# Moving the first-graph preparation of the scaled second weight and the beta bias row into the graph body of a hand-synchronised two-layer hypergraph convolution

A Trainium2 kernel in raw Bass, reviewed for correctness before it was run.

## The reference

~~~python
import numpy as np
import jax
import jax.numpy as jnp
def _softmax(x, axis=-1):
    return jax.nn.softmax(x, axis=axis)
def _gelu(x):
    return jax.nn.gelu(x, approximate=True)
def _silu(x):
    return jax.nn.silu(x)
def _sigmoid(x):
    return jax.nn.sigmoid(x)
def _layernorm(x, axis=-1, eps=1e-05):
    m = jnp.mean(x, axis=axis, keepdims=True)
    v = jnp.var(x, axis=axis, keepdims=True)
    return (x - m) / jnp.sqrt(v + eps)
def _scatter_add(tgt, idx, src, axis=0):
    return tgt.at[idx].add(src)
def _segment_sum(src, seg, n):
    return jax.ops.segment_sum(src, seg, n)
kernel_name = 'mk_adj_resnorm_d1_adj_r2_25e19c'
def setup_inputs(seed: int=0):
    np.random.seed(seed)
    _w = jnp.asarray
    def _rec_inputs():
        import jax
        import jax.numpy as jnp
        _gk = jax.random.key(seed)
        x = 7.22e-05 + 1 * jax.random.normal(jax.random.fold_in(_gk, 1), (8, 1024, 256), jnp.float32)
        _a = jax.random.bernoulli(jax.random.fold_in(_gk, 2), 0.015625, (8, 1024, 1024))
        _a = jnp.logical_or(_a, jnp.swapaxes(_a, -1, -2))
        _a = jnp.logical_or(_a, jnp.eye(1024, dtype=bool))
        _af = _a.astype(jnp.float32)
        _af = _af * jax.random.uniform(jax.random.fold_in(_gk, 3), (8, 1024, 1024), jnp.float32, 0.05, 1)
        adj = _af
        return (x, adj)
    x, adj = _rec_inputs()
    def _L0_gnn_setup():
        import jax, jax.numpy as jnp
        import numpy as np
        EPS_LN = 1e-05
        def hypergraph_conv(x, adj, W, b):
            N, C, _ = adj.shape
            H = (adj != 0).astype(x.dtype)
            w = adj.reshape(N, -1)[:, :C]
            xw = jnp.einsum('ncd,hd->nch', x, W)
            Dn = jnp.einsum('nce,ne->nc', H, w)
            Dn = jnp.where(Dn > 0, 1.0 / Dn, 0.0)
            Be = H.sum(axis=1)
            Be = jnp.where(Be > 0, 1.0 / Be, 0.0)
            m = Be[:, :, None] * jnp.einsum('nce,nch->neh', H, xw)
            out = Dn[:, :, None] * jnp.einsum('nce,neh->nch', H, m)
            return out + b
        def layer_norm(x, g, b):
            mu = jnp.mean(x, axis=-1, keepdims=True)
            var = jnp.var(x, axis=-1, keepdims=True)
            return (x - mu) * jax.lax.rsqrt(var + EPS_LN) * g + b
        key = jax.random.key(seed)
        ks = jax.random.split(key, 4)
        N, C, Din, Dh, Dout = (16, 512, 256, 512, 256)
        x = jax.random.normal(ks[0], (N, C, Din), dtype=jnp.float32)
        adj = jax.random.uniform(ks[1], (N, C, C), dtype=jnp.float32, minval=0.1, maxval=1.0)
        W1 = jax.random.normal(ks[2], (Dh, Din), dtype=jnp.float32) * (1.0 / np.sqrt(Din))
        b1 = jnp.zeros((Dh,), dtype=jnp.float32)
        gamma = jnp.ones((Dh,), dtype=jnp.float32)
        beta = jnp.zeros((Dh,), dtype=jnp.float32)
        W2 = jax.random.normal(ks[3], (Dout, Dh), dtype=jnp.float32) * (1.0 / np.sqrt(Dh))
        b2 = jnp.zeros((Dout,), dtype=jnp.float32)
        return {'x': x, 'adj': adj, 'W1': W1, 'b1': b1, 'gamma': gamma, 'beta': beta, 'W2': W2, 'b2': b2}
    _L0_gnn_all = _L0_gnn_setup()
    _L0_gnn_in = {k: v for k, v in _L0_gnn_all.items() if k in ('W1', 'b1', 'gamma', 'beta', 'W2', 'b2')}
    del _L0_gnn_all
    return {'x': x, 'adj': adj, 'L0_gnn_W1': _L0_gnn_in['W1'], 'L0_gnn_b1': _L0_gnn_in['b1'], 'L0_gnn_gamma': _L0_gnn_in['gamma'], 'L0_gnn_beta': _L0_gnn_in['beta'], 'L0_gnn_W2': _L0_gnn_in['W2'], 'L0_gnn_b2': _L0_gnn_in['b2']}
def reference(x, adj, L0_gnn_W1, L0_gnn_b1, L0_gnn_gamma, L0_gnn_beta, L0_gnn_W2, L0_gnn_b2):
    import jax
    import jax.numpy as jnp
    def _L0_gnn_ref(x, adj, W1, b1, gamma, beta, W2, b2):
        import jax, jax.numpy as jnp
        import numpy as np
        EPS_LN = 1e-05
        def hypergraph_conv(x, adj, W, b):
            N, C, _ = adj.shape
            H = (adj != 0).astype(x.dtype)
            w = adj.reshape(N, -1)[:, :C]
            xw = jnp.einsum('ncd,hd->nch', x, W)
            Dn = jnp.einsum('nce,ne->nc', H, w)
            Dn = jnp.where(Dn > 0, 1.0 / Dn, 0.0)
            Be = H.sum(axis=1)
            Be = jnp.where(Be > 0, 1.0 / Be, 0.0)
            m = Be[:, :, None] * jnp.einsum('nce,nch->neh', H, xw)
            out = Dn[:, :, None] * jnp.einsum('nce,neh->nch', H, m)
            return out + b
        def layer_norm(x, g, b):
            mu = jnp.mean(x, axis=-1, keepdims=True)
            var = jnp.var(x, axis=-1, keepdims=True)
            return (x - mu) * jax.lax.rsqrt(var + EPS_LN) * g + b
        h = jax.nn.relu(hypergraph_conv(x, adj, W1, b1))
        h = layer_norm(h, gamma, beta)
        y = hypergraph_conv(h, adj, W2, b2)
        return y + x
    x = _layernorm(x + _L0_gnn_ref(x, adj, L0_gnn_W1, L0_gnn_b1, L0_gnn_gamma, L0_gnn_beta, L0_gnn_W2, L0_gnn_b2), axis=-1)
    return x
_drawn_inputs = setup_inputs
def setup_inputs(seed=0):
    import zlib
    import numpy as np
    out = dict(_drawn_inputs(seed))
    spreads = {'L0_gnn_b1': (0.0, 0.1),
     'L0_gnn_gamma': (1.0, 0.2),
     'L0_gnn_beta': (0.0, 0.1),
     'L0_gnn_b2': (0.0, 0.1)}
    factors = {}
    for name, (base, spread) in spreads.items():
        noise = np.random.default_rng([zlib.crc32(name.encode()), seed]).standard_normal(out[name].shape)
        drawn = base * np.exp(spread * noise) if base else spread * noise
        out[name] = jnp.asarray(drawn.astype(out[name].dtype))
    for name, factor in factors.items():
        out[name] = (out[name] * factor).astype(out[name].dtype)
    return out
~~~

## The kernel before

This version deadlocked:

~~~text
DeadlockException: Deadlock detected!
simulate(): machine quiescent with 62 timeline(s) still parked — deadlock:
  core 0 I-1000: parked on DeviceAcquire { device: Engine { engine: Pool, component: WAIT_STAGE }, role: OTHER, parts: DeviceParts { mask: 65535, mode: 0 } }
  core 0 I-1002: parked on DeviceAcquire { device: Engine { engine: Pool, component: WAIT_STAGE }, role: OTHER, parts: DeviceParts { mask: 65535, mode: 0 } }
  core 0 I-1004: parked on DeviceAcquire { device: Engine { engine: Pool, component: WAIT_STAGE }, role: OTHER, parts: DeviceParts { mask: 65535, mode: 0 } }
  core 0 I-1006: parked on DeviceAcquire { device: Engine { engine: Pool, component: WAIT_STAGE }, role: OTHER, parts: DeviceParts { mask: 65535, mode: 0 } }
  core 0 I-1008: parked on DeviceAcquire { device: Engine { engine: Pool, component: WAIT_STAGE }, role: OTHER, parts: DeviceParts { mask: 65535, mode: 0 } }
  core 0 I-1010: parked on DeviceAcquire { device: Engine { engine: Pool, component: ISSUE_QUEUE }, role: OTHER, parts: DeviceParts { mask: 65535, mode: 0 } }
  core 0 I-1393: parked on SemWait { wait: SyncWait { sync_type: semaphore, id: 116, ant_name: Some("bw_done"), wait_mode: sem_ge_imm, wait_value: Some(1), wait_reg: None }, receive_overhead_ns: 7 }
  core 0 I-1394: parked on DeviceAcquire { device: Engine { engine: DVE, component: WAIT_STAGE }, role: OTHER, parts: DeviceParts { mask: 65535, mode: 0 } }
[cut]
~~~

~~~python
from contextlib import ExitStack
import concourse.bass as bass
from concourse import mybir
P = 128
F32 = mybir.dt.float32
F32R = mybir.dt.float32r
BF16 = mybir.dt.bfloat16
ALU = mybir.AluOpType
ACT = mybir.ActivationFunctionType
EPS = 1e-5
SLOTS = 4
BANK = 512
T_LAG = 4
Q_LAG = 5
def graph_kernel(nc: bass.Bass, x, adj, w1t, b1, gamma, beta, w2t, b2, out):
    N, C, D = x.shape
    DH = w1t.shape[1]
    K = C // P
    DB = D // P
    HB = DH // P
    CH = C // BANK
    PAIRS = K // 2
    assert C == K * P and D * 2 == BANK and DH == BANK and K == 8 and SLOTS * 2 == K and N >= 3
    adj_rows = adj.rearrange("n (p k) e -> n p k e", k=K)
    x_rows = x.rearrange("n (p k) d -> n p k d", k=K)
    out_rows = out.rearrange("n (p k) d -> n p k d", k=K)
    with ExitStack() as ctx:
        def sb(name, shape, dt=F32):
            return ctx.enter_context(nc.sbuf_tensor(name, shape, dt))
        def sem(name):
            return ctx.enter_context(nc.semaphore(name))
        adj_sb = sb("adj_sb", [P, SLOTS, C])
        H = sb("H", [P, K, C], F32R)
        HT = sb("HT", [P, K, C], F32R)
        x_sb = sb("x_sb", [P, K, D])
        resid = sb("resid", [P, K, D])
        feat = sb("feat", [P, K, 2 * D], F32R)
        mid = sb("mid", [P, K, 2 * D], F32R)
        shared = nc.sbuf_base
        vT = sb("vT", [P, 2, DB, C], F32R)
        H16 = nc.alloc_sbuf_tensor_at("H16", [P, K, C], BF16, offset=shared)
        hid = sb("hid", [P, K, DH])
        hidT = sb("hidT", [P, 2, 2, HB, P], F32R)
        w1p = sb("w1p", [P, 2, DB, DH], F32R)
        w2p = sb("w2p", [P, HB, 2 * D], F32R)
        w_row = sb("w_row", [P, C])
        b1_row = sb("b1_row", [P, DH])
        b2_row = sb("b2_row", [P, D])
        bw_row = sb("bw_row", [P, D])
        ident = sb("ident", [P, P])
        ident16 = sb("ident16", [P, P], BF16)
        scaled_lo = sb("scaled_lo", [P, 2, D])
        add_lo = sb("add_lo", [P, 2, D])
        whole = sb("whole", [P, 2, D])
        y_sb = sb("y_sb", [P, 4, D])
        gcol = sb("gcol", [P, HB])
        bcol = sb("bcol", [P, HB])
        half = sb("half", [P, K])
        count = sb("count", [P, K])
        count1 = sb("count1", [P, K])
        binv = sb("binv", [P, K])
        dsum = sb("dsum", [P, K])
        dsafe = sb("dsafe", [P, K])
        drec = sb("drec", [P, K])
        dinv = sb("dinv", [P, K])
        stats = sb("stats", [P, K, 6])
        mv = sb("mv", [P, K, 2])
        veps = sb("veps", [P, K])
        rstd = sb("rstd", [P, K])
        stats2 = sb("stats2", [P, K, 6])
        mv2 = sb("mv2", [P, K, 2])
        veps2 = sb("veps2", [P, K])
        rstd2 = sb("rstd2", [P, K])
        banks = [ctx.enter_context(nc.psum_tensor(f"bank{i}", [P, BANK], F32)) for i in range(8)]
        w1_raw = resid[:, 0:4, :].rearrange("p a d -> p (a d)").rearrange("p (b h) -> p b h", b=DB)
        w2_raw = resid[:, 4:8, :]
        beta_cols = hid[:, 0, :].rearrange("p (b m) -> p b m", b=HB)
        ssum = hid[:, 0:K // 2, :].rearrange("p a (b d) -> p (a b) d", d=D)
        prod_junk = hid[:, 6:8, :].rearrange("p a h -> p (a h)")
        adj_in = [sem(f"adj_in{i}") for i in range(SLOTS)]
        x_in, w_in, weights_in = sem("x_in"), sem("w_in"), sem("weights_in")
        y_out = [sem(f"y_out{i}") for i in range(2)]
        ident_zero, ident_set, half_set = sem("ident_zero"), sem("ident_set"), sem("half_set")
        w_hi, w_lo, w2_scaled, beta_set = sem("w_hi"), sem("w_lo"), sem("w2_scaled"), sem("beta_set")
        bw_done, bw_set = sem("bw_done"), sem("bw_set")
        h16_set, h_even, h_odd = sem("h16_set"), sem("h_even"), sem("h_odd")
        ht_done, ht_set = sem("ht_done"), sem("ht_set")
        x_hi, x_lo, resid_set = sem("x_hi"), sem("x_lo"), sem("resid_set")
        count_set, binv_set = sem("count_set"), sem("binv_set")
        dsum_set, dsafe_set, drec_set, dinv_set = sem("dsum_set"), sem("dsafe_set"), sem("drec_set"), sem("dinv_set")
        u_done, v_done, z_done, tT_done = sem("u_done"), sem("v_done"), sem("z_done"), sem("tT_done")
        q_done, p_done, s_done = sem("q_done"), sem("p_done"), sem("s_done")
        u_scaled, u_whole, u_hi, u_lo = sem("u_scaled"), sem("u_whole"), sem("u_hi"), sem("u_lo")
        p_scaled, p_whole, p_hi, p_lo = sem("p_scaled"), sem("p_whole"), sem("p_hi"), sem("p_lo")
        v_hi, v_lo = sem("v_hi"), sem("v_lo")
        z_set, relu_set, bn_set, mv_set = sem("z_set"), sem("relu_set"), sem("bn_set"), sem("mv_set")
        veps_set, rstd_set, t_set = sem("veps_set"), sem("rstd_set"), sem("t_set")
        tT_hi, tT_lo = sem("tT_hi"), sem("tT_lo")
        q_copied, q_beta, q_whole, q_hi, q_lo = (sem("q_copied"), sem("q_beta"), sem("q_whole"),
                                                 sem("q_hi"), sem("q_lo"))
        s_scaled, s_resid, s_set = sem("s_scaled"), sem("s_resid"), sem("s_set")
        bn2_set, mv2_set, veps2_set, rstd2_set, y_set = (sem("bn2_set"), sem("mv2_set"),
                                                         sem("veps2_set"), sem("rstd2_set"), sem("y_set"))
        def over_graphs(eng, body):
            body(0, True, False)
            with eng.Fori(0, N - 2) as m:
                body(m + 1, False, False)
            body(N - 1, False, True)
        block = ctx.enter_context(nc.Block())
        @block.sync
        def _(sp):
            def load_adj(n, k):
                sp.dma_start(adj_sb[:, k % SLOTS, :], adj_rows[n, :, k, :]).then_inc(adj_in[k % SLOTS], 16)
            def store_result(n):
                for i in range(PAIRS):
                    sp.wait_ge(y_set, n * K + 2 * i + 2)
                    sp.dma_start(out_rows[n, :, 2 * i:2 * i + 2, :],
                                 y_sb[:, 2 * (i % 2):2 * (i % 2) + 2, :]).then_inc(y_out[i % 2], 16)
            for k in range(SLOTS):
                load_adj(0, k)
            sp.dma_start(x_sb[:], x_rows[0]).then_inc(x_in, 16)
            for k in range(SLOTS, K):
                sp.wait_ge(h16_set, k - SLOTS + 1)
                load_adj(0, k)
            def graph(n, first, last):
                if not last:
                    for k in range(SLOTS):
                        sp.wait_ge(h16_set, n * K + K - SLOTS + k + 1)
                        load_adj(n + 1, k)
                    sp.wait_ge(dsum_set, (n + 1) * K)
                    sp.dma_start(w_row[:], adj[n + 1, 0, :].partition_broadcast(P)).then_inc(w_in, 16)
                if not first:
                    store_result(n - 1)
                if not last:
                    for k in range(SLOTS, K):
                        sp.wait_ge(h16_set, (n + 1) * K + k - SLOTS + 1)
                        load_adj(n + 1, k)
                        if k == SLOTS + 1:
                            sp.wait_ge(resid_set, 2 * (n + 1))
                            sp.dma_start(x_sb[:], x_rows[n + 1]).then_inc(x_in, 16)
                else:
                    store_result(n)
            over_graphs(sp, graph)
            for i in range(2):
                sp.wait_ge(y_out[i], 16 * N * PAIRS // 2)
        @block.scalar
        def _(act):
            act.dma_start(w1_raw, w1t.rearrange("(b p) h -> p b h", p=P)).then_inc(weights_in, 16)
            act.dma_start(w2_raw, w2t.rearrange("(b p) d -> p b d", p=P)).then_inc(weights_in, 16)
            act.dma_start(w_row[:], adj[0, 0, :].partition_broadcast(P)).then_inc(w_in, 16)
            act.dma_start(b1_row[:], b1.partition_broadcast(P)).then_inc(weights_in, 16)
            act.dma_start(b2_row[:], b2.partition_broadcast(P)).then_inc(weights_in, 16)
            act.dma_start(gcol[:], gamma).then_inc(weights_in, 16)
            act.dma_start(bcol[:], beta).then_inc(weights_in, 16)
            def odd_h(n, k):
                act.wait_ge(h16_set, n * K + k + 1)
                nc.scalar.activation(H[:, k, :], H16[:, k, :], ACT.Copy).then_inc(h_odd, 1)
            def x_high(n, i):
                if i == 0:
                    act.wait_ge(x_in, 16 * (n + 1))
                nc.scalar.activation(feat[:, 2 * i:2 * i + 2, 0:D], x_sb[:, 2 * i:2 * i + 2, :],
                                     ACT.Copy).then_inc(x_hi, 1)
            for k in (1, 3):
                odd_h(0, k)
            for i in range(PAIRS):
                x_high(0, i)
            for k in (5, 7):
                odd_h(0, k)
            act.wait_ge(weights_in, 96)
            nc.scalar.activation(w1p[:, 0], w1_raw, ACT.Copy).then_inc(w_hi, 1)
            act.wait_ge(w2_scaled, HB)
            nc.scalar.activation(w2p[:, :, 0:D], w2_raw, ACT.Copy).then_inc(w_hi, 1)
            def graph(n, first, last):
                def store_ht(j):
                    act.wait_ge(ht_done, n * K + j + 1)
                    nc.scalar.activation(HT[:, j, :], banks[4 + j % 2][:, :].bitcast(BF16), ACT.Copy,
                                         accum_out=count[:, j:j + 1]).then_inc(ht_set, 1)
                if not first:
                    act.wait_ge(s_done, n * K)
                    act.wait_ge(binv_set, n * K)
                store_ht(0)
                store_ht(1)
                for j in range(K):
                    act.wait_ge(u_done, n * K + j + 1)
                    act.wait_ge(binv_set, n * K + j + 1)
                    if j >= 2:
                        act.wait_ge(u_whole, n * K + j - 1)
                    elif not first:
                        act.wait_ge(s_resid, n * K)
                    nc.scalar.activation(scaled_lo[:, j % 2, :], banks[6 + j % 2][:, D:2 * D], ACT.Copy,
                                         scale=binv[:, j:j + 1]).then_inc(u_scaled, 1)
                    act.wait_ge(u_whole, n * K + j + 1)
                    nc.scalar.activation(mid[:, j, 0:D], whole[:, j % 2, :], ACT.Copy).then_inc(u_hi, 1)
                    if j + 2 < K:
                        store_ht(j + 2)
                for g in range(DB * CH):
                    h, b = g // DB, g % DB
                    act.wait_ge(v_done, n * DB * CH + g + 1)
                    nc.scalar.activation(vT[:, 0, b, h * BANK:(h + 1) * BANK], banks[g][:, :],
                                         ACT.Copy).then_inc(v_hi, 1)
                for step in range(K + Q_LAG + 1):
                    j = step - Q_LAG - 1
                    if 0 <= j:
                        act.wait_ge(q_done, n * K + j + 1)
                        if j >= 2:
                            act.wait_ge(q_beta, n * K + j - 1)
                        nc.scalar.activation(scaled_lo[:, j % 2, :], banks[2 + j % 2][:, D:2 * D],
                                             ACT.Copy).then_inc(q_copied, 1)
                    if step < K:
                        act.wait_ge(z_set, n * K + step + 1)
                        nc.scalar.activation(hid[:, step, :], hid[:, step, :], ACT.Relu).then_inc(relu_set, 1)
                    if 0 <= j:
                        act.wait_ge(q_whole, n * K + j + 1)
                        nc.scalar.activation(feat[:, j, 0:D], whole[:, j % 2, :], ACT.Copy).then_inc(q_hi, 1)
                    j = step - T_LAG
                    if 0 <= j < K:
                        act.wait_ge(tT_done, n * K + j + 1)
                        if j >= 2:
                            act.wait_ge(q_done, n * K + j - 1)
                        nc.scalar.activation(hidT[:, j % 2, 0].rearrange("p b m -> p (b m)"), banks[j % 2][:, :],
                                             ACT.Copy).then_inc(tT_hi, 1)
                for j in range(K):
                    act.wait_ge(p_done, n * K + j + 1)
                    if j < 2:
                        act.wait_ge(q_beta, n * K + K)
                    else:
                        act.wait_ge(p_whole, n * K + j - 1)
                    nc.scalar.activation(scaled_lo[:, j % 2, :], banks[4 + j % 4][:, D:2 * D], ACT.Copy,
                                         scale=binv[:, j:j + 1]).then_inc(p_scaled, 1)
                    act.wait_ge(p_whole, n * K + j + 1)
                    nc.scalar.activation(mid[:, j, 0:D], whole[:, j % 2, :], ACT.Copy).then_inc(p_hi, 1)
                if not last:
                    odd_h(n + 1, 1)
                    odd_h(n + 1, 3)
                for j in range(K):
                    act.wait_ge(s_done, n * K + j + 1)
                    if j < 2:
                        act.wait_ge(p_whole, n * K + K)
                    else:
                        act.wait_ge(s_resid, n * K + j - 1)
                    nc.scalar.activation(scaled_lo[:, j % 2, :], banks[j % 4][:, D:2 * D], ACT.Copy,
                                         scale=dinv[:, j:j + 1]).then_inc(s_scaled, 1)
                    if not last:
                        if j < 2:
                            odd_h(n + 1, 5 + 2 * j)
                        elif j < 2 + PAIRS:
                            x_high(n + 1, j - 2)
            over_graphs(act, graph)
        @block.gpsimd
        def _(pool):
            nc.gpsimd.memset(ident[:], 0.0).then_inc(ident_zero, 1)
            nc.gpsimd.memset(ident16[:], 0.0).then_inc(ident_zero, 1)
            nc.gpsimd.memset(half[:], -0.5).then_inc(half_set, 1)
            pool.wait_ge(ident_zero, 2)
            for m in (ident, ident16):
                nc.gpsimd.affine_select(out=m[:], in_=m[:], compare_op=ALU.not_equal, fill=1.0, base=0,
                                        pattern=[[-1, P]], channel_multiplier=1).then_inc(ident_set, 1)
            pool.wait_ge(half_set, 1)
            def output_power(n, group, size):
                lo = group % (K // size) * size if size < K else 0
                pool.wait_ge(veps2_set, n + 1 + (group if size < K else 0))
                nc.gpsimd.tensor_tensor(rstd2[:, lo:lo + size], veps2[:, lo:lo + size], half[:, 0:size],
                                        ALU.pow).then_inc(rstd2_set, 1)
            def graph(n, first, last):
                for j in range(K):
                    pool.wait_ge(u_hi, n * K + j + 1)
                    nc.gpsimd.tensor_tensor(mid[:, j, D:2 * D], whole[:, j % 2, :], mid[:, j, 0:D].bitcast(F32),
                                            ALU.subtract).then_inc(u_lo, 1)
                if not first:
                    output_power(n - 1, 0, K)
                for step in range(K + Q_LAG + 1):
                    j = step - Q_LAG - 1
                    if 0 <= j:
                        pool.wait_ge(q_copied, n * K + j + 1)
                        if j >= 2:
                            pool.wait_ge(q_whole, n * K + j - 1)
                        elif not first:
                            pool.wait_ge(s_set, n * K)
                        nc.gpsimd.tensor_tensor(add_lo[:, j % 2, :], scaled_lo[:, j % 2, :], bw_row[:],
                                                ALU.add).then_inc(q_beta, 1)
                        pool.wait_ge(q_hi, n * K + j + 1)
                        nc.gpsimd.tensor_tensor(feat[:, j, D:2 * D], whole[:, j % 2, :],
                                                feat[:, j, 0:D].bitcast(F32), ALU.subtract).then_inc(q_lo, 1)
                    if 3 <= step <= K + 1 and step % 2:
                        i = (step - 3) // 2
                        pool.wait_ge(veps_set, n * PAIRS + i + 1)
                        nc.gpsimd.tensor_tensor(rstd[:, 2 * i:2 * i + 2], veps[:, 2 * i:2 * i + 2], half[:, 0:2],
                                                ALU.pow).then_inc(rstd_set, 1)
                for j in range(K):
                    pool.wait_ge(p_hi, n * K + j + 1)
                    nc.gpsimd.tensor_tensor(mid[:, j, D:2 * D], whole[:, j % 2, :], mid[:, j, 0:D].bitcast(F32),
                                            ALU.subtract).then_inc(p_lo, 1)
                pool.wait_ge(resid_set, 2 * (n + 1))
                for j in range(K):
                    pool.wait_ge(s_scaled, n * K + j + 1)
                    if j < 2:
                        pool.wait_ge(q_whole, n * K + K)
                    else:
                        pool.wait_ge(s_set, n * K + j - 1)
                    nc.gpsimd.tensor_tensor(add_lo[:, j % 2, :], scaled_lo[:, j % 2, :], resid[:, j, :],
                                            ALU.add).then_inc(s_resid, 1)
                    if last and j % 2 and j > 1:
                        output_power(n, j // 2 - 1, 2)
                if last:
                    output_power(n, PAIRS - 1, 2)
            over_graphs(pool, graph)
        @block.vector
        def _(dve):
            def set_h16(n, k):
                dve.wait_ge(adj_in[k % SLOTS], 16 * (2 * n + k // SLOTS + 1))
                nc.vector.tensor_scalar(H16[:, k, :], adj_sb[:, k % SLOTS, :], 0.0, None,
                                        ALU.not_equal).then_inc(h16_set, 1)
            def even_h(n, k):
                dve.wait_ge(h16_set, n * K + k + 1)
                nc.vector.tensor_copy(H[:, k, :], H16[:, k, :]).then_inc(h_even, 1)
            def x_low(n, i):
                dve.wait_ge(x_hi, n * PAIRS + i + 1)
                nc.vector.tensor_tensor(feat[:, 2 * i:2 * i + 2, D:2 * D], x_sb[:, 2 * i:2 * i + 2, :],
                                        feat[:, 2 * i:2 * i + 2, 0:D].bitcast(F32), ALU.subtract).then_inc(x_lo, 1)
            for k in range(SLOTS):
                set_h16(0, k)
                if k % 2 == 0:
                    even_h(0, k)
            for i in range(PAIRS):
                x_low(0, i)
            for k in range(SLOTS, K):
                set_h16(0, k)
                if k % 2 == 0:
                    even_h(0, k)
            dve.wait_ge(weights_in, 96)
            for b in range(HB):
                nc.vector.tensor_copy(beta_cols[:, b, :], bcol[:, b:b + 1].to_broadcast([P, P])).then_inc(beta_set, 1)
            dve.wait_ge(w_hi, 1)
            nc.vector.tensor_tensor(w1p[:, 1], w1_raw, w1p[:, 0].bitcast(F32), ALU.subtract).then_inc(w_lo, 1)
            dve.wait_ge(bw_done, 1)
            nc.vector.tensor_copy(bw_row[:], banks[0][:, 0:D]).then_inc(bw_set, 1)
            for b in range(HB):
                nc.vector.tensor_scalar(w2_raw[:, b, :], w2_raw[:, b, :], gcol[:, b:b + 1], None,
                                        ALU.mult).then_inc(w2_scaled, 1)
            dve.wait_ge(w2_scaled, HB)
            dve.wait_ge(w_hi, 2)
            nc.vector.tensor_tensor(w2p[:, :, D:2 * D], w2_raw, w2p[:, :, 0:D].bitcast(F32),
                                    ALU.subtract).then_inc(w_lo, 1)
            def output_stats(n, j):
                dve.wait_ge(s_set, n * K + j + 1)
                nc.vector.bn_stats(stats2[:, j, :], ssum[:, j, :]).then_inc(bn2_set, 1)
            def output_aggregate(j):
                nc.vector.bn_aggr(mv2[:, j, :], stats2[:, j, :]).then_inc(mv2_set, 1)
            def output_epsilon(n, lo, size):
                dve.wait_ge(mv2_set, n * K + lo + size)
                nc.vector.tensor_scalar(veps2[:, lo:lo + size], mv2[:, lo:lo + size, 1], EPS, None,
                                        ALU.add).then_inc(veps2_set, 1)
            def output_pair(n, i, powers):
                dve.wait_ge(rstd2_set, powers)
                if i >= 2:
                    dve.wait_ge(y_out[i % 2], 16 * (n * (PAIRS // 2) + i // 2))
                for j in (2 * i, 2 * i + 1):
                    nc.vector.tensor_scalar(y_sb[:, j % 4, :], ssum[:, j, :], mv2[:, j, 0:1], rstd2[:, j:j + 1],
                                            ALU.subtract, ALU.mult).then_inc(y_set, 1)
            def graph(n, first, last):
                def combine(j, scaled, done, bank):
                    dve.wait_ge(scaled, n * K + j + 1)
                    nc.vector.scalar_tensor_tensor(whole[:, j % 2, :], bank[:, 0:D], binv[:, j:j + 1],
                                                   scaled_lo[:, j % 2, :], ALU.mult, ALU.add).then_inc(done, 1)
                def row_sum(k):
                    if k > 0:
                        dve.wait_ge(dsum_set, n * K + k)
                    (dve.wait_ge(h_odd, n * PAIRS + k // 2 + 1) if k % 2
                     else dve.wait_ge(h_even, n * PAIRS + k // 2 + 1))
                    nc.vector.tensor_tensor_reduce(out=prod_junk, in0=H[:, k, :].bitcast(F32), in1=w_row[:],
                                                   scale=1.0, scalar=0.0, op0=ALU.mult, op1=ALU.add,
                                                   accum_out=dsum[:, k:k + 1]).then_inc(dsum_set, 1)
                if not first:
                    dve.wait_ge(tT_done, n * K)
                    dve.wait_ge(p_lo, n * K)
                dve.wait_ge(w_in, 16 * (n + 1))
                for j in range(K):
                    dve.wait_ge(ht_set, n * K + j + 1)
                    nc.vector.tensor_scalar(count1[:, j:j + 1], count[:, j:j + 1], 1.0, None,
                                            ALU.max).then_inc(count_set, 1)
                    dve.wait_ge(count_set, n * K + j + 1)
                    nc.vector.reciprocal(binv[:, j:j + 1], count1[:, j:j + 1]).then_inc(binv_set, 1)
                    if j < K - 2:
                        row_sum(j)
                    if j >= 2:
                        dve.wait_ge(u_lo, n * K + j - 1)
                    combine(j, u_scaled, u_whole, banks[6 + j % 2])
                def v_low(g):
                    h, b = g // DB, g % DB
                    dve.wait_ge(v_hi, n * DB * CH + g + 1)
                    nc.vector.tensor_tensor(vT[:, 1, b, h * BANK:(h + 1) * BANK], banks[g][:, :],
                                            vT[:, 0, b, h * BANK:(h + 1) * BANK].bitcast(F32),
                                            ALU.subtract).then_inc(v_lo, 1)
                if not first:
                    for j in range(K):
                        if j > 0:
                            dve.wait_ge(bn2_set, (n - 1) * K + j)
                        output_stats(n - 1, j)
                        if j > 0:
                            output_aggregate(j - 1)
                    dve.wait_ge(bn2_set, n * K)
                row_sum(K - 2)
                if not first:
                    output_aggregate(K - 1)
                    output_epsilon(n - 1, 0, K)
                v_low(0)
                row_sum(K - 1)
                dve.wait_ge(dsum_set, (n + 1) * K)
                nc.vector.scalar_tensor_tensor(dsafe[:], dsum[:], 0.0, dsum[:], ALU.is_le,
                                               ALU.max).then_inc(dsafe_set, 1)
                dve.wait_ge(dsafe_set, n + 1)
                nc.vector.reciprocal(drec[:], dsafe[:]).then_inc(drec_set, 1)
                dve.wait_ge(drec_set, n + 1)
                nc.vector.scalar_tensor_tensor(dinv[:], dsum[:], 0.0, drec[:], ALU.is_gt,
                                               ALU.mult).then_inc(dinv_set, 1)
                if not first:
                    output_pair(n - 1, 0, n)
                v_low(1)
                if not first:
                    output_pair(n - 1, 1, n)
                    output_pair(n - 1, 2, n)
                v_low(2)
                if not first:
                    output_pair(n - 1, 3, n)
                v_low(3)
                dve.wait_ge(dinv_set, n + 1)
                if not first:
                    dve.wait_ge(y_set, n * K)
                for step in range(K + Q_LAG + 1):
                    if step % 2 == 0 and T_LAG <= step < K + T_LAG:
                        i = (step - T_LAG) // 2
                        dve.wait_ge(rstd_set, n * PAIRS + i + 1)
                        for j in (2 * i, 2 * i + 1):
                            nc.vector.tensor_scalar(hid[:, j, :], hid[:, j, :], mv[:, j, 0:1], rstd[:, j:j + 1],
                                                    ALU.subtract, ALU.mult).then_inc(t_set, 1)
                    if step < K:
                        dve.wait_ge(z_done, n * K + step + 1)
                        nc.vector.scalar_tensor_tensor(hid[:, step, :], banks[4 + step % 4][:, :],
                                                       dinv[:, step:step + 1], b1_row[:],
                                                       ALU.mult, ALU.add).then_inc(z_set, 1)
                    if 1 < step <= K + 1:
                        dve.wait_ge(bn_set, n * K + step - 1)
                    j = step - Q_LAG - 1
                    if 0 <= j:
                        dve.wait_ge(q_beta, n * K + j + 1)
                        if j < 2:
                            dve.wait_ge(u_lo, n * K + K)
                        else:
                            dve.wait_ge(q_lo, n * K + j - 1)
                        nc.vector.tensor_tensor(whole[:, j % 2, :], banks[2 + j % 2][:, 0:D], add_lo[:, j % 2, :],
                                                ALU.add).then_inc(q_whole, 1)
                    if 0 < step <= K:
                        dve.wait_ge(relu_set, n * K + step)
                        nc.vector.bn_stats(stats[:, step - 1, :], hid[:, step - 1, :]).then_inc(bn_set, 1)
                    if 1 < step <= K + 1:
                        j = step - 2
                        nc.vector.bn_aggr(mv[:, j, :], stats[:, j, :]).then_inc(mv_set, 1)
                        if j % 2:
                            dve.wait_ge(mv_set, n * K + j + 1)
                            nc.vector.tensor_scalar(veps[:, j - 1:j + 1], mv[:, j - 1:j + 1, 1], EPS, None,
                                                    ALU.add).then_inc(veps_set, 1)
                    j = step - T_LAG
                    if 0 <= j < K:
                        dve.wait_ge(tT_hi, n * K + j + 1)
                        nc.vector.tensor_tensor(hidT[:, j % 2, 1].rearrange("p b m -> p (b m)"),
                                                banks[j % 2][:, :],
                                                hidT[:, j % 2, 0].rearrange("p b m -> p (b m)").bitcast(F32),
                                                ALU.subtract).then_inc(tT_lo, 1)
                def residual(i):
                    b = slice(i * K // 2, (i + 1) * K // 2)
                    nc.vector.scalar_tensor_tensor(resid[:, b, :], x_sb[:, b, :], 2.0,
                                                   b2_row[:].unsqueeze(1).to_broadcast([P, K // 2, D]),
                                                   ALU.mult, ALU.add).then_inc(resid_set, 1)
                if not first:
                    dve.wait_ge(s_resid, n * K)
                residual(0)
                if not last:
                    dve.wait_ge(z_done, n * K + K)
                    set_h16(n + 1, 0)
                dve.wait_ge(q_lo, n * K + K)
                for j in range(K):
                    if j >= 2:
                        dve.wait_ge(p_lo, n * K + j - 1)
                    combine(j, p_scaled, p_whole, banks[4 + j % 4])
                    if j == 0:
                        residual(1)
                    if not last and j + 1 < K:
                        set_h16(n + 1, j + 1)
                if not last:
                    dve.wait_ge(p_done, n * K + K)
                    even_h(n + 1, 0)
                    even_h(n + 1, 2)
                for j in range(K):
                    if last and j > 0:
                        dve.wait_ge(bn2_set, n * K + j)
                    dve.wait_ge(s_resid, n * K + j + 1)
                    nc.vector.scalar_tensor_tensor(ssum[:, j, :], banks[j % 4][:, 0:D], dinv[:, j:j + 1],
                                                   add_lo[:, j % 2, :], ALU.mult, ALU.add).then_inc(s_set, 1)
                    if not last:
                        if j < 2:
                            even_h(n + 1, 4 + 2 * j)
                        elif j >= 3 and j < 3 + PAIRS:
                            x_low(n + 1, j - 3)
                    else:
                        if j > 0:
                            output_aggregate(j - 1)
                        if j > 0 and j % 2 == 0:
                            output_epsilon(n, j - 2, 2)
                        output_stats(n, j)
                        if j >= 4 and j % 2 == 0:
                            output_pair(n, j // 2 - 2, N - 1 + j // 2 - 1)
                if last:
                    output_pair(n, PAIRS - 2, N - 1 + PAIRS - 1)
                    dve.wait_ge(bn2_set, n * K + K)
                    output_aggregate(K - 1)
                    output_epsilon(n, K - 2, 2)
                    output_pair(n, PAIRS - 1, N - 1 + PAIRS)
            over_graphs(dve, graph)
        @block.tensor
        def _(pe):
            pe.wait_ge(ident_set, 2)
            def graph(n, first, last):
                def transpose_h(j):
                    if j >= 2:
                        pe.wait_ge(ht_set, n * K + j - 1)
                    elif j == 0 and not first:
                        pe.wait_ge(p_whole, n * K)
                    for k in range(K):
                        if j == 0:
                            pe.wait_ge(h16_set, n * K + k + 1)
                        mm = nc.tensor.transpose(banks[4 + j % 2][:, :].bitcast(BF16)[:, k * P:(k + 1) * P],
                                                 H16[:, k, j * P:(j + 1) * P], ident16[:])
                    mm.then_inc(ht_done, 1)
                transpose_h(0)
                transpose_h(1)
                pe.wait_ge(x_lo, PAIRS * (n + 1))
                pe.wait_ge(h_even, PAIRS * (n + 1))
                pe.wait_ge(h_odd, PAIRS * (n + 1))
                for j in range(K):
                    if j >= 2:
                        pe.wait_ge(u_whole, n * K + j - 1)
                    for k in range(K):
                        mm = nc.tensor.matmul(banks[6 + j % 2][:, :], H[:, k, j * P:(j + 1) * P], feat[:, k, :],
                                              start=(k == 0), stop=(k == K - 1))
                    mm.then_inc(u_done, 1)
                    if j + 2 < K:
                        transpose_h(j + 2)
                if first:
                    pe.wait_ge(beta_set, HB)
                    pe.wait_ge(weights_in, 96)
                    for b in range(HB):
                        mm = nc.tensor.matmul(banks[0][:, 0:D], beta_cols[:, b, :], w2_raw[:, b, :],
                                              start=(b == 0), stop=(b == HB - 1))
                    mm.then_inc(bw_done, 1)
                if not first:
                    pe.wait_ge(s_set, n * K)
                else:
                    pe.wait_ge(bw_set, 1)
                for g in range(DB * CH):
                    h, b = g // DB, g % DB
                    for k in range(K):
                        for part in range(2):
                            if g == 0:
                                pe.wait_ge((u_hi, u_lo)[part], n * K + k + 1)
                                pe.wait_ge(ht_set, n * K + k + 1)
                            mm = nc.tensor.matmul(banks[g][:, :], mid[:, k, part * D + b * P:part * D + (b + 1) * P],
                                                  HT[:, k, h * BANK:(h + 1) * BANK],
                                                  start=(k == 0 and part == 0), stop=(k == K - 1 and part == 1))
                    mm.then_inc(v_done, 1)
                if first:
                    pe.wait_ge(w_lo, 2)
                for step in range(K + Q_LAG):
                    j = step
                    if j < K:
                        if j % 4 == 0:
                            pe.wait_ge(v_lo, n * DB * CH + (j // 4 + 1) * DB)
                        if j >= 4:
                            pe.wait_ge(z_set, n * K + j - 3)
                        for b in range(DB):
                            for part in range(2):
                                for wpart in range(2):
                                    mm = nc.tensor.matmul(banks[4 + j % 4][:, :], vT[:, part, b, j * P:(j + 1) * P],
                                                          w1p[:, wpart, b, :], start=(b + part + wpart == 0),
                                                          stop=(b + part + wpart == DB + 1))
                        mm.then_inc(z_done, 1)
                    j = step - T_LAG
                    if 0 <= j < K:
                        pe.wait_ge(t_set, n * K + j + 1)
                        if j >= 2:
                            pe.wait_ge(tT_lo, n * K + j - 1)
                        for b in range(HB):
                            mm = nc.tensor.transpose(banks[j % 2][:, b * P:(b + 1) * P],
                                                     hid[:, j, b * P:(b + 1) * P], ident[:])
                        mm.then_inc(tT_done, 1)
                    j = step - Q_LAG
                    if 0 <= j:
                        pe.wait_ge(tT_lo, n * K + j + 1)
                        if j >= 2:
                            pe.wait_ge(q_whole, n * K + j - 1)
                        for b in range(HB):
                            for part in range(2):
                                mm = nc.tensor.matmul(banks[2 + j % 2][:, :], hidT[:, j % 2, part, b, :],
                                                      w2p[:, b, :], start=(b + part == 0), stop=(b + part == HB))
                        mm.then_inc(q_done, 1)
                for j in range(0, K, 2):
                    for k in range(K):
                        if j == 0:
                            pe.wait_ge(q_lo, n * K + k + 1)
                        for jj in (j, j + 1):
                            if k == 0 and jj >= 4:
                                pe.wait_ge(p_whole, n * K + jj - 3)
                            mm = nc.tensor.matmul(banks[4 + jj % 4][:, :], H[:, k, jj * P:(jj + 1) * P],
                                                  feat[:, k, :], start=(k == 0), stop=(k == K - 1))
                            if k == K - 1:
                                mm.then_inc(p_done, 1)
                for j in range(0, K, 2):
                    for k in range(K):
                        if j == 0:
                            pe.wait_ge(p_lo, n * K + k + 1)
                        for jj in (j, j + 1):
                            if k == 0 and jj >= 4:
                                pe.wait_ge(s_set, n * K + jj - 3)
                            mm = nc.tensor.matmul(banks[jj % 4][:, :], HT[:, k, jj * P:(jj + 1) * P],
                                                  mid[:, k, :], start=(k == 0), stop=(k == K - 1))
                            if k == K - 1:
                                mm.then_inc(s_done, 1)
            over_graphs(pe, graph)
def kernel(**inputs):
    import numpy as np
    import concourse.bacc as bacc
    from concourse.bass_utils import run_bass_kernel_spmd
    laid_out = {
        "x": inputs["x"], "adj": inputs["adj"],
        "w1t": np.asarray(inputs["L0_gnn_W1"]).T, "b1": inputs["L0_gnn_b1"],
        "gamma": np.asarray(inputs["L0_gnn_gamma"]).reshape(-1, P).T,
        "beta": np.asarray(inputs["L0_gnn_beta"]).reshape(-1, P).T,
        "w2t": np.asarray(inputs["L0_gnn_W2"]).T, "b2": inputs["L0_gnn_b2"],
    }
    nc = bacc.Bacc("TRN2", target_bir_lowering=False, num_devices=1)
    arrays, args = {}, []
    for name, value in laid_out.items():
        a = np.ascontiguousarray(value)
        arrays[f"in_{name}"] = a
        args.append(nc.dram_tensor(f"in_{name}", a.shape, mybir.dt.from_np(a.dtype), kind="ExternalInput").ap())
    shape = arrays["in_x"].shape
    args.append(nc.dram_tensor("out_0", shape, F32, kind="ExternalOutput").ap())
    graph_kernel(nc, *args)
    result = run_bass_kernel_spmd(nc, [arrays], core_ids=[0])
    return result.results[0]["out_0"]
~~~

## The change

The kernel runs two hypergraph convolutions, a layer norm between them and a residual layer norm over eight graphs, with every engine scheduled by hand through semaphores. The change moves three pieces of work from before the first graph to after that graph's first aggregation loop: the copy of the beta bias row, the gamma scaling of the second weight, and its high/low split on the scalar and vector engines. The tensor engine issues the bias matmul at that same point, so each engine now meets its partners in the order in which they produce.

~~~diff
--- before.py
+++ after.py
@@ -167,10 +167,8 @@
             for k in (5, 7):
                 odd_h(0, k)
             act.wait_ge(weights_in, 96)
             nc.scalar.activation(w1p[:, 0], w1_raw, ACT.Copy).then_inc(w_hi, 1)
-            act.wait_ge(w2_scaled, HB)
-            nc.scalar.activation(w2p[:, :, 0:D], w2_raw, ACT.Copy).then_inc(w_hi, 1)
             def graph(n, first, last):
                 def store_ht(j):
                     act.wait_ge(ht_done, n * K + j + 1)
                     nc.scalar.activation(HT[:, j, :], banks[4 + j % 2][:, :].bitcast(BF16), ACT.Copy,
@@ -192,8 +190,11 @@
                     act.wait_ge(u_whole, n * K + j + 1)
                     nc.scalar.activation(mid[:, j, 0:D], whole[:, j % 2, :], ACT.Copy).then_inc(u_hi, 1)
                     if j + 2 < K:
                         store_ht(j + 2)
+                if first:
+                    act.wait_ge(w2_scaled, HB)
+                    nc.scalar.activation(w2p[:, :, 0:D], w2_raw, ACT.Copy).then_inc(w_hi, 1)
                 for g in range(DB * CH):
                     h, b = g // DB, g % DB
                     act.wait_ge(v_done, n * DB * CH + g + 1)
                     nc.scalar.activation(vT[:, 0, b, h * BANK:(h + 1) * BANK], banks[g][:, :],
@@ -331,17 +332,8 @@
             for b in range(HB):
                 nc.vector.tensor_copy(beta_cols[:, b, :], bcol[:, b:b + 1].to_broadcast([P, P])).then_inc(beta_set, 1)
             dve.wait_ge(w_hi, 1)
             nc.vector.tensor_tensor(w1p[:, 1], w1_raw, w1p[:, 0].bitcast(F32), ALU.subtract).then_inc(w_lo, 1)
-            dve.wait_ge(bw_done, 1)
-            nc.vector.tensor_copy(bw_row[:], banks[0][:, 0:D]).then_inc(bw_set, 1)
-            for b in range(HB):
-                nc.vector.tensor_scalar(w2_raw[:, b, :], w2_raw[:, b, :], gcol[:, b:b + 1], None,
-                                        ALU.mult).then_inc(w2_scaled, 1)
-            dve.wait_ge(w2_scaled, HB)
-            dve.wait_ge(w_hi, 2)
-            nc.vector.tensor_tensor(w2p[:, :, D:2 * D], w2_raw, w2p[:, :, 0:D].bitcast(F32),
-                                    ALU.subtract).then_inc(w_lo, 1)
             def output_stats(n, j):
                 dve.wait_ge(s_set, n * K + j + 1)
                 nc.vector.bn_stats(stats2[:, j, :], ssum[:, j, :]).then_inc(bn2_set, 1)
             def output_aggregate(j):
@@ -390,8 +382,18 @@
                     dve.wait_ge(v_hi, n * DB * CH + g + 1)
                     nc.vector.tensor_tensor(vT[:, 1, b, h * BANK:(h + 1) * BANK], banks[g][:, :],
                                             vT[:, 0, b, h * BANK:(h + 1) * BANK].bitcast(F32),
                                             ALU.subtract).then_inc(v_lo, 1)
+                if first:
+                    dve.wait_ge(bw_done, 1)
+                    nc.vector.tensor_copy(bw_row[:], banks[0][:, 0:D]).then_inc(bw_set, 1)
+                    for b in range(HB):
+                        nc.vector.tensor_scalar(w2_raw[:, b, :], w2_raw[:, b, :], gcol[:, b:b + 1], None,
+                                                ALU.mult).then_inc(w2_scaled, 1)
+                    dve.wait_ge(w2_scaled, HB)
+                    dve.wait_ge(w_hi, 2)
+                    nc.vector.tensor_tensor(w2p[:, :, D:2 * D], w2_raw, w2p[:, :, 0:D].bitcast(F32),
+                                            ALU.subtract).then_inc(w_lo, 1)
                 if not first:
                     for j in range(K):
                         if j > 0:
                             dve.wait_ge(bn2_set, (n - 1) * K + j)
~~~

## The check

The check is the build for the chip, then a run in the instruction-level simulator with its race detector on. The run must end, and the outputs must be finite and agree with the reference within bounds. The ways it can end:

A. it passes
B. a data race: two accesses to the same memory (SBUF, PSUM or DRAM) that nothing orders, a PSUM bank conflict among them
C. a semaphore race: a wait that different increments can meet, or an increment or clear that is not ordered with a wait and can change what the wait sees
D. deadlock or hang: instructions wait on each other for ever, whether the build finds the cycle, the simulator stops, or the run times out
E. NaN or inf turns up in an output or on the way
F. wrong values: finite, but they differ from the reference by more than the check allows
G. a read of memory that was never written or still holds another tile's data, or an access out of bounds
H. the build refuses the kernel: no space, an operand or instruction that the hardware rules do not allow, or a check of the builder such as low-precision accumulation
I. the chip stops the program with an error

## The review, before the run

**Old cycle.** PE issues the `bw_done` matmuls after its u loop, and from j=2 that loop needs `u_whole` from DVE. DVE now waits for `bw_done` only after its eight `combine` calls, so the cycle is gone. ACT waits for `w2_scaled` after its eighth `u_hi`, when nothing earlier still needs ACT. DVE then meets `w_hi` 2, PE meets `bw_set` before v and `w_lo` 2 before z. No cycle remains here.

**Moved data.**
- Bank 0 is written by the bias matmul, read after `bw_done`, and rewritten by v only after `bw_set`.
- `w2_raw` is scaled after PE has read it (`bw_done`). ACT reads it after `w2_scaled` 4, and `residual(1)` overwrites it after `w_hi` 2.
- `beta_cols` is `hid[:, 0, :]` and `prod_junk` is `hid[:, 6:8, :]`, so they are disjoint. z overwrites `hid[:, 0]` after `z_done`.
- Pool reads `bw_row` behind `q_copied`, which follows `bw_set` through PE and ACT.
- `weights_in` is six DMAs, 96, and every wait asks for 96.

**Rest of the schedule.**
- `H16` and `vT` share 16 KiB. `set_h16(n + 1, 0)` waits for the last `z_done`, and vT writes follow `v_done`, after all transposes.
- Banks: T 4–5, u 6–7, v 0–3, z 4–7, tT 0–1, q 2–3, p 4–7, s 0–3. Each reuse has a wait (`ht_set`, `u_whole`, `v_lo`, `z_set`, `tT_lo`, `q_whole`, `p_whole`, `s_set`).
- `scaled_lo`, `add_lo`, `whole` and `hidT` have j−2 waits, and these, `mid` and `feat` have waits across phases and graphs.
- `adj_in` counts of 16·(2n + k//4 + 1) match two loads per slot per graph. `x_sb` and `w_row` reload after `resid_set` and `dsum_set`.
- The z/t/q pipeline, traced over steps 0–13, closes; so do the `veps2_set` and `rstd2_set` counts of the last graph.
- The maths agrees: gamma is folded into W2, beta·W2 added before aggregation, 2x + b2 as residual, and high/low splits keep precision. Every PSUM and SBUF region read is first written.

**Least trusted place: `y_sb` across graphs.** It has four slots, and pairs 0 and 2 share slots 0–1. `output_pair` guards reuse only with `if i >= 2: dve.wait_ge(y_out[i % 2], 16 * (n * (PAIRS // 2) + i // 2))`. For pair 2 of graph n this is 16·(2n+1), which is store (n, 0).

Pair 0 of graph n overwrites slots last read by store (n−1, 2). That needs `y_out[0]` ≥ 16·2n, and no line waits for it. Pair 1 has the same gap with store (n−1, 3).

No other chain closes it. SP waits for `y_out` only at the very end, and `rstd2_set` comes from Pool, which never looks at `y_out`. For middle graphs DVE later waits for `adj_in` loads issued on SP behind those stores. The Trainium skill's page "DMA: Bandwidth & Descriptors" says completion is not FIFO per issuing engine, so that orders nothing.

In the last graph even that argument is missing. `output_pair(N-2, 2)` is stored, no load follows, and `output_pair(N-1, 0)` writes `y_sb[:, 0:2]` at j=4 of the s loop. With N=8, DVE's last `y_out[0]` wait before that write is 16·13 = 208, store (6, 0). Store (6, 2) is the fourteenth increment, 224.

In time the store finishes long before the overwrite, so values should be right. A detector that asks for an ordering should still report DVE's write against the store's read. The surrounding code orders even same-engine reuse (`dve.wait_ge(y_set, n * K)`), so this gap stands out. The main doubt is whether the detector judges by order or by overlap in time.

A 0.32, B 0.54, C 0.03, D 0.04, E 0.01, F 0.03, G 0.01, H 0.01, I 0.01

Forecast: B

## The result

The version failed with a data race.

~~~text
RaceCondition: Single-core race (core 0)
WRITE(y_sb) without proper synchronization with prior op READ(y_sb) that updates y_out0 to 224, but this WRITE only waited on y_out0 >= 208. The prior op is SDMA packets on HWDGE queue of SP (qSPDynamicHW) engines 0,1,2,3,4,5,6,7,8,9,10,11,12,13,14,15 (#105 on engine 0).
Prior Instruction I-214 :  SP DMACopy wait:S[y_set]>=54 out=[dt.float32@out_0_set+1573888:[[2048, 128], [1, 512]]] in=[dt.float32@y_sb_set:[[1024, 128], [1, 512]]] queue=qSPDynamicHW mode=Copy oob_is_err=True cce_op=AluOpType.bypass single_packet=False ant_dge_precooked=True  update:S[y_out0]+=16
Current Instruction I-2423 : DVE TensorScalarPtr wait:S[rstd2_set]>=8 out=[dt.float32@y_sb_set:[[1024, 128], [1, 256]]] in=[dt.float32@hid_set:[[4096, 128], [1, 256]], dt.float32@mv2_set:[[16, 128], [1, 1]], dt.float32@rstd2_set:[[8, 128], [1, 1]]] op0=AluOpType.subtract reverse0=False op1=AluOpType.mult reverse1=False apply_transpose=False is_tensor_scalar_addr=False is_scalar_tensor_tensor=False is_tensor_tensor_scan=False negate_second_output=False  update:S[y_set]++1
~~~

## The repair

A later version passed the same check. Against the failing version:

~~~diff
--- before.py
+++ after.py
@@ -52,7 +52,6 @@
         scaled_lo = sb("scaled_lo", [P, 2, D])
         add_lo = sb("add_lo", [P, 2, D])
         whole = sb("whole", [P, 2, D])
-        y_sb = sb("y_sb", [P, 4, D])
         gcol = sb("gcol", [P, HB])
         bcol = sb("bcol", [P, HB])
         half = sb("half", [P, K])
@@ -79,7 +78,7 @@
         prod_junk = hid[:, 6:8, :].rearrange("p a h -> p (a h)")
         adj_in = [sem(f"adj_in{i}") for i in range(SLOTS)]
         x_in, w_in, weights_in = sem("x_in"), sem("w_in"), sem("weights_in")
-        y_out = [sem(f"y_out{i}") for i in range(2)]
+        y_out = [sem(f"y_out{i}") for i in range(PAIRS)]
         ident_zero, ident_set, half_set = sem("ident_zero"), sem("ident_set"), sem("half_set")
         w_hi, w_lo, w2_scaled, beta_set = sem("w_hi"), sem("w_lo"), sem("w2_scaled"), sem("beta_set")
         bw_done, bw_set = sem("bw_done"), sem("bw_set")
@@ -115,7 +114,7 @@
                 for i in range(PAIRS):
                     sp.wait_ge(y_set, n * K + 2 * i + 2)
                     sp.dma_start(out_rows[n, :, 2 * i:2 * i + 2, :],
-                                 y_sb[:, 2 * (i % 2):2 * (i % 2) + 2, :]).then_inc(y_out[i % 2], 16)
+                                 ssum[:, 2 * i:2 * i + 2, :]).then_inc(y_out[i], 16)
             for k in range(SLOTS):
                 load_adj(0, k)
             sp.dma_start(x_sb[:], x_rows[0]).then_inc(x_in, 16)
@@ -141,8 +140,8 @@
                 else:
                     store_result(n)
             over_graphs(sp, graph)
-            for i in range(2):
-                sp.wait_ge(y_out[i], 16 * N * PAIRS // 2)
+            for i in range(PAIRS):
+                sp.wait_ge(y_out[i], 16 * N)
         @block.scalar
         def _(act):
             act.dma_start(w1_raw, w1t.rearrange("(b p) h -> p b h", p=P)).then_inc(weights_in, 16)
@@ -344,10 +343,8 @@
                                         ALU.add).then_inc(veps2_set, 1)
             def output_pair(n, i, powers):
                 dve.wait_ge(rstd2_set, powers)
-                if i >= 2:
-                    dve.wait_ge(y_out[i % 2], 16 * (n * (PAIRS // 2) + i // 2))
                 for j in (2 * i, 2 * i + 1):
-                    nc.vector.tensor_scalar(y_sb[:, j % 4, :], ssum[:, j, :], mv2[:, j, 0:1], rstd2[:, j:j + 1],
+                    nc.vector.tensor_scalar(ssum[:, j, :], ssum[:, j, :], mv2[:, j, 0:1], rstd2[:, j:j + 1],
                                             ALU.subtract, ALU.mult).then_inc(y_set, 1)
             def graph(n, first, last):
                 def combine(j, scaled, done, bank):
@@ -426,8 +423,6 @@
                     output_pair(n - 1, 3, n)
                 v_low(3)
                 dve.wait_ge(dinv_set, n + 1)
-                if not first:
-                    dve.wait_ge(y_set, n * K)
                 for step in range(K + Q_LAG + 1):
                     if step % 2 == 0 and T_LAG <= step < K + T_LAG:
                         i = (step - T_LAG) // 2
@@ -436,6 +431,8 @@
                             nc.vector.tensor_scalar(hid[:, j, :], hid[:, j, :], mv[:, j, 0:1], rstd[:, j:j + 1],
                                                     ALU.subtract, ALU.mult).then_inc(t_set, 1)
                     if step < K:
+                        if step < PAIRS and not first:
+                            dve.wait_ge(y_out[step], 16 * n)
                         dve.wait_ge(z_done, n * K + step + 1)
                         nc.vector.scalar_tensor_tensor(hid[:, step, :], banks[4 + step % 4][:, :],
                                                        dinv[:, step:step + 1], b1_row[:],
~~~

## Which parts matter

Each of these was run through the same check:

- the repair without its part at lines 55 to 55 (from `y_sb = sb("y_sb", [P, 4, D])`) of the failing version: passed the check
- only the part of the repair at lines 118 to 118 (from `y_sb[:, 2 * (i % 2):2 * (i % 2) + 2, :]).then_inc(y_out[i % 2], 16)`) of the failing version: was refused by the build ("IndexError: list index out of range /   line 143, in _: over_graphs(sp, graph) /   line 107, in over_graphs: body(m + 1, False, False)")
- only the part of the repair at lines 144 to 145 (from `for i in range(2):`) of the failing version: was refused by the build ("IndexError: list index out of range /   line 649, in kernel: graph_kernel(nc, *args) /   line 110, in graph_kernel: @block.sync")
- only the part of the repair at lines 347 to 350 (from `if i >= 2:`) of the failing version: read memory that it had not written, or went out of bounds ("RuntimeError: Attempt to read data for sbuf tensor y_sb (id: 28) accessed memory that's uninitialized")
- only the part of the repair at lines 429 to 439 (from `if not first:`) of the failing version: was refused by the build ("IndexError: list index out of range /   line 308, in graph_kernel: @block.vector /   line 520, in _: over_graphs(dve, graph)")
- the repair without its part at lines 82 to 82 (from `y_out = [sem(f"y_out{i}") for i in range(2)]`) of the failing version: was refused by the build ("IndexError: list index out of range /   line 142, in _: over_graphs(sp, graph) /   line 106, in over_graphs: body(m + 1, False, False)")

## Why

The fault lies in the reuse of `y_sb`, which the change did not touch. The version before it deadlocked, so no run of that version could reach this place.

`y_sb` has four slots. Pair i of a graph is written to slots 2·(i % 2) and 2·(i % 2) + 1, so pairs 0 and 2 share slots 0–1 and pairs 1 and 3 share slots 2–3. The stores of pairs 0 and 2 both raise `y_out[0]`, two increments of 16 per graph. The only guard for the writer is

`if i >= 2:`
`dve.wait_ge(y_out[i % 2], 16 * (n * (PAIRS // 2) + i // 2))`

Pairs 0 and 1 wait for no store at all, although they overwrite slots that the previous graph's pairs 2 and 3 may still be leaving.

The message can be counted out:

- **Prior op.** The store waits for `y_set` ≥ n·8 + 2i + 2 = 54, which gives n = 6, i = 2. The output offset 1573888 = 6·262144 + 4·256 agrees. It is the fourteenth store on `y_out[0]`, hence 224.
- **Write.** It waits for `rstd2_set` ≥ 8. In the last graph `output_pair(n, j // 2 - 2, N - 1 + j // 2 - 1)` at j = 4 gives pair 0 with 7 + 1 = 8.
- **Last wait.** DVE's last wait on `y_out[0]` before that is pair 2 of graph 6: 16·(12 + 1) = 208, which covers store (6, 0) but not store (6, 2).

By the same count pair 1 of graph 7 lacks an order after store (6, 3). The message does not name it.

In earlier graphs the guard has the same hole, but SP issues the `load_adj` for k = 4 to 7 behind each store group. DVE waits for those loads in `set_h16` before the next graph's pair 0. The last graph has no such loads. That fits a report only there, though no run isolates it.

The repair drops the shared slots. `output_pair` now writes in place over `ssum`, and the store reads `ssum`. Pair i occupies exactly `hid[:, i, :]`. With one semaphore per pair, `dve.wait_ge(y_out[step], 16 * n)` before z writes `hid[:, step, :]` waits for store (n−1, step). The last graph's stores have no later overwriter. This is a real ordering by completion, so it cures the race.

The removed `dve.wait_ge(y_set, n * K)` is covered by the new waits, since each store itself waits for `y_set`. The final wait follows the new counts: each semaphore ends at 16·8 = 128, while the old target was 256.

The runs show that deleting the `y_sb` declaration is only tidying. The other parts depend on each other. Three of them alone index past the two-entry `y_out`, as does the repair without the longer list. The part at `if i >= 2:` alone leaves the store reading an unwritten `y_sb`. Those failures concern consistency, so no run tests the `y_out[step]` wait by itself.

A smaller repair, not run, would keep `y_sb` and make the `y_out` wait unconditional. Its formula already gives 16·14 = 224 for pair 0 of graph 7. The run with the deadlock repair alone ended in the race report, so it does not itself show a clean finish, but the write it names belongs to graph 7, well past the first graph.

## On a chip

Nothing on a chip would hold DVE's write back, so a late store (6, 2) would send graph 7's rows out as graph 6's. The Trainium skill's page on DMA gives the completion semaphore as the order a kernel author has. By the code, most of graph 7's work lies between store and overwrite, so harm looks unlikely, but no chip run is shown.

## The review in hindsight

The forecast was right, and the deciding step was comparing DVE's last wait with the count of the store it overwrites: "DVE's last `y_out[0]` wait before that write is 16·13 = 208, store (6, 0). Store (6, 2) is the fourteenth increment, 224." Both numbers, the store and the overwriting pair appear in the message. The stated doubt about order or overlap in time was settled for order: the message speaks only of what was waited on.

One step was too strong. For the middle graphs the review said that completion is not FIFO, "so that orders nothing". The store only reads `y_sb`, and the Trainium skill's page on DMA says that within one queue of one engine a later descriptor's completion does guarantee that an earlier one has finished reading. The stores and the `adj` loads both go out on SP and both span 128 partitions, which by that page puts both on all 16 engines. The middle graphs were therefore better covered than the review allowed, and the report falls in the last graph, where those loads are missing.

## What to carry to other kernels

For a ring of buffers drained by DMA, write down for every writer which store last read the slot and what count that store leaves, across the graph boundary as well as inside one graph. A guard such as `if i >= 2` that is right for the first trip leaves the first slots of every later trip unguarded. Check the last trip separately, since loads that ordered the earlier trips by accident may not be issued there. After a deadlock is cured, recheck the code that no earlier run could reach.
